# A change to a kernel

A Trainium2 kernel in raw Bass. Each change is traced through the code before it is run; then its result is given, and at the end why.

## The inputs

From the reference program:

~~~python
kernel_name = 'mk_perceiver_d1_seqx_r4_9ce5fa'
~~~

The reference program's inputs, by name, type and shape:

~~~text
x: float32 [2, 256, 256]
ctx_1024: float32 [2, 4096, 256]
L0_xattn_Wq: float32 [256, 1024]
L0_xattn_bq: float32 [1024]
L0_xattn_Wk: float32 [256, 1024]
L0_xattn_bk: float32 [1024]
L0_xattn_Wv: float32 [256, 1024]
L0_xattn_bv: float32 [1024]
L0_xattn_Wo: float32 [1024, 256]
L0_xattn_bo: float32 [256]
L0_attn_W_q: float32 [256, 256]
L0_attn_W_k: float32 [256, 256]
L0_attn_W_v: float32 [256, 256]
L0_attn_W_o: float32 [256, 256]
L0_attn_W_down_kv: float32 [256, 64]
L0_attn_W_up_k: float32 [64, 256]
L0_attn_W_up_v: float32 [64, 256]
L0_ffn_w_gate: float32 [704, 256]
L0_ffn_w_up: float32 [704, 256]
L0_ffn_w_down: float32 [256, 704]
~~~

## The kernel

This version passes the check below. Parts that the changes do not touch are left out, as marked.

~~~python
from contextlib import ExitStack
import concourse.bass as bass
from concourse import mybir
ALU = mybir.AluOpType
ACT = mybir.ActivationFunctionType
AX = mybir.AxisListType
F32 = mybir.dt.float32
F32R = mybir.dt.float32r
P = 128
class Tail:
    def __init__(self, st, nc, ctxT_hi, ctxT_lo, D, DL, F, S, B, H):
        KT, QT, FT = D // P, S // P, (F + P - 1) // P
        room = 2 * ctxT_hi.shape[1] * ctxT_hi.shape[2]
        def take(name, shape):
# ... lines 15 to 19 left out
            return st.enter_context(nc.sbuf_tensor(name, [P] + shape, F32))
# ... lines 21 to 23 left out
        self.win = take("ff_win", [2, FT, D])
# ... lines 25 to 30 left out
        self.kT, self.v, self.qT = take("sa_kT", [KT, B * S]), take("sa_v", [B * QT, D]), take("sa_qT", [KT, B * S])
# ... lines 32 to 36 left out
        sem = lambda name: st.enter_context(nc.semaphore(name))
# ... lines 38 to 40 left out
        self.decay_ok, self.kv_ok = sem("sa_decay_ok"), sem("sa_kv_ok")
        self.kvT_ps, self.kvT_ok, self.wc_ps, self.wc_ok = (sem(n) for n in ("sa_kvT_ps", "sa_kvT_ok", "sa_wc_ps",
                                                                              "sa_wc_ok"))
def perceiver_layer(nc, x, ctx, Wq, bq, Wk, bk, Wv, bv, Wo, bo, W_q, W_k, W_v, W_o, W_down_kv, W_up_k, W_up_v, w_gate,
                    w_up, w_down, out):
    B, S, D = x.shape
    DL, F = W_down_kv.shape[1], w_gate.shape[0]
    CTX = ctx.shape[1]
    KT = D // P
    HD = 64
    H = Wq.shape[1] // HD
    QT = S // P
    CH = 1024
    NCH = CTX // CH
    PIECE = 512
    NP = CTX // PIECE
    GH = 4
    GD = GH * HD
# ... lines 59 to 62 left out
    LEAD = 4
    KPP = PIECE // P
    TB = CH // (2 * P)
    KRING = 2
    VRING = 7
    ORING = 5
    PRING = 3
    SCALE = float(HD) ** -0.5
    EPS = 1e-5
    FIRST = 4
# ... lines 73 to 90 left out
    with ExitStack() as st:
        def sem(name):
            return st.enter_context(nc.semaphore(name))
        ident = st.enter_context(nc.sbuf_tensor("ident", [P, P], F32))
        y = st.enter_context(nc.sbuf_tensor("y", [P, R, D], F32))
        with nc.sbuf_tensor("ctxT_hi", [P, KT, CTX], F32R) as ctxT_hi, nc.sbuf_tensor("ctxT_lo", [P, KT, CTX], F32R) as ctxT_lo:
            pass
        tail = Tail(st, nc, ctxT_hi, ctxT_lo, D, DL, F, S, B, H)
        own = ExitStack()
        def ps(name, shape):
            return own.enter_context(nc.psum_tensor(name, shape, F32))
        def tile(name, shape, dt=F32):
            return own.enter_context(nc.sbuf_tensor(name, shape, dt))
        psS = ps("psS", [P, QT, CH])
        psT = ps("psT", [P, 2, 512])
        psO = ps("psO", [P, 512])
        psW = ps("psW", [P, 512])
        kT = tile("kT", [P, KRING, 2, 2, PIECE], F32R)
# ... lines 109 to 112 left out
        prob = tile("prob", [P, 3, CH])
        pT_hi = tile("pT_hi", [P, PRING, 512], F32R)
        pT_lo = tile("pT_lo", [P, PRING, 512], F32R)
        oT = tile("oT", [P, GH // 2, ORING, S])
        olow = tile("olow", [HD, S])
        wraw = tile("wraw", [P, 2, KT, GD])
        wo = tile("wo", [P, 2, D])
        wk_s = tile("wk_s", [P, 2, KT, GD], F32R)
        wv_s = tile("wv_s", [P, 2, KT, GD], F32R)
        wq_s = tile("wq_s", [P, 2, KT, GD], F32R)
        qraw = tile("qraw", [P, 2, S])
        q_hi = tile("q_hi", [P, 2, 2, S], F32R)
        q_lo = tile("q_lo", [P, 2, 2, S], F32R)
        xnT_hi = tile("xnT_hi", [P, KT, B * S], F32R)
        xnT_lo = tile("xnT_lo", [P, KT, B * S], F32R)
# ... lines 128 to 137 left out
        oweighed = tile("oweighed", [P, NCH, 2 * HD])
        on = tile("on", [P, QT, GD])
        o2T = oweighed[:, :, :].rearrange("p (t c) d -> p t (c d)", t=2)
        bkT = tile("bkT", [P, H // 2])
        bvT = tile("bvT", [P, H // 2])
        bqT = tile("bqT", [P, H // 2])
# ... lines 144 to 147 left out
        s_bn = tile("sa_bn", [P, 6])
        s_mv = tile("sa_mv", [P, R, 2])
        lv, lw, lt, lr = (tile(f"sa_l{i}", [P, R]) for i in range(4))
        s_eps = tile("sa_eps", [P, 1])
# ... lines 152 to 159 stand in the diff
                  oweighed[:, :, :].rearrange("p a d -> p (a d)")]
        s_x, s_bias = sem("s_x"), sem("s_bias")
        staged = [sem(f"staged{i}") for i in range(FIRST)]
        cst_in = sem("cst_in")
        raw_k, raw_v, raw_q, wo_in = sem("raw_k"), sem("raw_v"), sem("raw_q"), sem("wo_in")
        ident_ok, const_ok, bq8_ok = sem("ident_ok"), sem("const_ok"), sem("bq8_ok")
        ln_step, sd_ok, xn_ok, xnT_ps, xnT_h, xnT_l = (sem(f"ln{i}") for i in range(6))
        prep_ps, prep_h, prep_l = sem("prep_ps"), sem("prep_h"), sem("prep_l")
        k_ps, kraw_ok, khi_ok, k_split = sem("k_ps"), sem("kraw_ok"), sem("khi_ok"), sem("k_split")
# ... lines 169 to 174 stand in the diff
            sem(i) for i in ("negM_ok", "dif_ok", "edif_ok", "le_ok", "L_ok", "rL_ok", "wts_ok"))
        post_ps, comb = sem("post_ps"), sem("comb")
        o2_ps, o2_ok, y_ps, y_ok = sem("o2_ps"), sem("o2_ok"), sem("y_ps"), sem("y_ok")
        olow_ok = sem("olow_ok")
        bo_in, bo_ok, part = sem("bo_in"), sem("bo_ok"), sem("part")
        def wait(eng, s, val):
            if val > 0:
                eng.wait_ge(s, val)
# ... lines 183 to 190 left out
        def unit_at(u):
            piece = u // KT % NP
            return u % KT, slice(piece * PIECE, (piece + 1) * PIECE)
        def visit_first(n):
# ... lines 195 to 206 stand in the diff
        def late(name, shape):
            return st.enter_context(nc.sbuf_tensor(name, [P] + shape, F32))
        def kept(name, tiles, taken):
            size = 0
# ... lines 211 to 220 left out
        sw, wc, wu, hm, decay, win, wdn = tail.w, tail.wc, tail.wu[0:DL, :, :], tail.hm[:, :], tail.decay[:, :, :], tail.win, tail.wdn
        w_in, wg_in, wu_in, wd_in, masks = tail.w_in, tail.wg_in, tail.wu_in, tail.wd_in, tail.masks
        decay_ok, wc_ok = tail.decay_ok, tail.wc_ok
        s_xnT, latT, s_kT, s_v, s_qT, s_t = tail.xnT, tail.latT[0:DL, :], tail.kT, tail.v, tail.qT, tail.t
# ... lines 225 to 252 left out
        wq, wp, wt_ps, wt_ok = sem("ff_wq"), sem("ff_wp"), sem("ff_wt_ps"), sem("ff_wt_ok")
        fstat_ok, root, fxn_ok = sem("ff_stat"), sem("ff_root"), sem("ff_xnok")
        guess_ok = sem("ff_guess")
        first_v, first_p, chain, fsd_ok = (sem(n) for n in ("ff_first_v", "ff_first_p", "ff_chain", "ff_sdok"))
        xt_ps, xt_ok = sem("ff_xt_ps"), sem("ff_xt_ok")
        gate_ps, up_ps, eg_ok, gu_free = sem("ff_gate"), sem("ff_up"), sem("ff_eg"), sem("ff_gufree")
        hT_more = sem("ff_hTmore")
        hT_ps, hT_ok, d_ps, res_ok, stored = (sem(n) for n in ("ff_hTps", "ff_hTok", "ff_dps", "ff_res", "ff_out"))
        eps_ok = sem("sa_eps_ok")
        x1_ok, stat_ok, lguess, lroot, sxn_ok = (sem(f"sa_{i}") for i in ("x1", "stat", "lguess", "lroot", "xnok"))
        proj_ps, proj_ok = sem("sa_proj_ps"), sem("sa_proj_ok")
        qm_ok, qm_more, top_ok, ninth = sem("sa_qm_ok"), sem("sa_qm_more"), sem("sa_top_ok"), sem("ff_ninth")
        ss_ok, smax_ok, sexp_ok = sem("sa_s_ok"), sem("sa_max"), sem("sa_exp")
        st_ok, pT_ok, sav_ok = sem("sa_t"), sem("sa_pTok"), sem("sa_av")
        rl_ok, on_ok, turned, oT_ok, out_ps = (sem(n) for n in ("sa_rlok", "sa_on", "sa_turned", "sa_oTok", "sa_out_ps"))
# ... lines 268 to 305 left out
        @block.sync
        def _(sp):
            rows = lambda w, g: w.rearrange("(t p) n -> p t n", p=P)[:, :, cols(g)]
            def load_k(g):
# ... lines 310 to 324 stand in the diff
                if u > KT * FIRST:
                    wait(sp, prep_ps, u)
                if b == 1 and piece == 0:
# ... lines 328 to 343 stand in the diff
                    load_q(g + 1)
                    load_v(g + 1)
                if g == 0:
                    load_piece(0, 5)
                    load_piece(0, 6)
                    load_k(1)
                    load_piece(0, 7)
                    wait(sp, prep_ps, KT * NP)
                    sp.dma_start(cst[:, 0, :], bo.rearrange("(o n) -> o n", o=1).to_broadcast([P, D]))\
                        .then_inc(bo_in, 16)
                elif g == GP // 2 - 1:
                    for piece in range(3):
                        load_piece(1, piece)
                    load_k(g + 1)
                    for piece in range(3, 6):
                        load_piece(1, piece)
                elif g + 1 < GP:
                    load_k(g + 1)
# ... lines 362 to 365 left out
            wait(sp, k_ps, N)
            wait(sp, v_ps, N)
            for i, a in ((0, W_k), (1, W_v)):
                sp.dma_start(tail.w[:, i, :, :], a.rearrange("(t p) n -> p t n", p=P)).then_inc(tail.w_in[i], 16)
            sp.dma_start(tail.wd[:, :, :], W_down_kv.rearrange("(t p) n -> p t n", p=P)).then_inc(tail.w_in[4], 16)
            for i, a in ((2, W_q), (3, W_o)):
                sp.dma_start(tail.w[:, i, :, :], a.rearrange("(t p) n -> p t n", p=P)).then_inc(tail.w_in[i], 16)
            full = F // P * P
            sp.dma_start(tail.wu[0:DL, 0, :], W_up_k).then_inc(tail.w_in[5], 16)
            sp.dma_start(tail.wu[0:DL, 1, :], W_up_v).then_inc(tail.w_in[6], 16)
            wait(sp, tail.zero_ok, 1)
            for i, a, done in ((0, w_gate, tail.wg_in), (1, w_up, tail.wu_in)):
                sp.dma_start(tail.win[:, i, 0:F // P, :], a[0:full, :].rearrange("(j p) d -> p j d", p=P))\
                    .then_inc(done, 16)
                sp.dma_start(tail.win[0:F - full, i, F // P, :], a[full:F, :]).then_inc(done, 16)
            sp.dma_start(tail.wdn[:, :, :], w_down.rearrange("(t p) f -> p t f", p=P)).then_inc(tail.wd_in, 16)
            for r in range(R):
                sp.wait_ge(res_ok, r + 1)
                sp.dma_start(out.rearrange("b (t p) d -> p (b t) d", p=P)[:, r, :], res[:, r, :]).then_inc(stored, 16)
            sp.wait_ge(stored, 16 * R)
        @block.gpsimd
        def _(pool):
            pool.memset(ident[:, :], 0.0).then_inc(const_ok, 1)
            pool.memset(epst[:, :], EPS / SCALE ** 2).then_inc(const_ok, 1)
            pool.memset(s_eps[:, :], EPS).then_inc(eps_ok, 1)
            pool.wait_ge(const_ok, 2)
# ... lines 392 to 407 stand in the diff
                    wait(pool, q_ok, n + 1)
                    pool.tensor_copy(q_hi[other, 1, p, :], qraw[own, p, :]).then_inc(q_ok, 1)
                wait(pool, q_ok, n + 3)
                pool.tensor_tensor(q_lo[:, 0, p, :], qraw[:, p, :], q_hi[:, 0, p, :].bitcast(F32), ALU.subtract)\
                    .then_inc(q_ok, 1)
                for half in range(2):
                    own, other = slice(HD * half, HD * half + HD), slice(HD - HD * half, 2 * HD - HD * half)
                    wait(pool, q_ok, n + 4)
                    pool.tensor_tensor(q_lo[other, 1, p, :], qraw[own, p, :], q_hi[own, 0, p, :].bitcast(F32),
# ... lines 417 to 433 stand in the diff
                    old = m - VRING
                    wait(pool, av_ok, 4 * (old // GH * GH + GH - 1) + old % GH + 1)
                heads = vraw[:, :].rearrange("p (k h d) -> p k h d", k=2, h=GH)
                pool.tensor_copy(v[:, m % VRING, :, :, 0, :], heads).then_inc(v_hi, 1)
                wait(pool, v_hi, m + 1)
                pool.tensor_tensor(v[:, m % VRING, :, :, 1, :], heads, v[:, m % VRING, :, :, 0, :].bitcast(F32),
                                   ALU.subtract).then_inc(v_lo, 1)
                wait(pool, v_lo, m + 1)
            def newton(variance, minus_half, trial, inverse, done, base):
                pool.tensor_scalar(minus_half, variance, -0.5, None, ALU.mult).then_inc(done, 1)
                pool.tensor_scalar(inverse, inverse, GUESS, None, ALU.mult).then_inc(done, 1)
                for i in range(3):
# ... lines 446 to 450 left out
                    pool.tensor_scalar(trial, trial, 1.5, None, ALU.add).then_inc(done, 1)
                    pool.wait_ge(done, base + 5 + 4 * i)
                    pool.tensor_tensor(inverse, inverse, trial, ALU.mult).then_inc(done, 1)
            def input_norm(b):
                rows = slice(QT * b, QT * b + QT)
                pool.wait_ge(lguess, 2 * b + 2)
                newton(lv[:, rows], lw[:, rows], lt[:, rows], lr[:, rows], lroot, ROOT_OPS * b)
                pool.wait_ge(lroot, ROOT_OPS * (b + 1))
                for r in range(QT * b, QT * b + QT):
# ... lines 460 to 471 stand in the diff
                g, k = n // STEPS, n % STEPS
                if g + 1 < GP:
                    if k == 4:
                        wait(pool, q_ps, 2 * (g + 1))
                        split_w(g + 1, 1, wq_s, raw_q, wq_ok)
                    if k in (13, 15):
                        split_q(g + 1, (k - 13) // 2)
                    if k == STEPS - LEAD - 1:
                        wait(pool, k_ps, n + LEAD + 1)
                        split_w(g + 1, 1, wk_s, raw_k, wk_ok)
                        wait(pool, v_ps, n + LEAD + 1)
                        split_w(g + 1, 0, wv_s, raw_v, wv_ok)
                if n == FIRST + KT * FIRST:
                    wait(pool, bo_in, 16)
                    wait(pool, xn_ok, B * QT)
                    pool.tensor_tensor(y[:, :, :], y[:, :, :], cst[:, 0, :].unsqueeze(1).to_broadcast([P, B * QT, D]),
                                       ALU.add).then_inc(bo_ok, 1)
                if n == N - 7:
                    input_norm(0)
                split_piece(n + LEAD)
                split_v(n + LEAD)
# ... lines 493 to 502 left out
            wait(pool, k_ps, N)
            wait(pool, v_ps, N)
            pool.memset(tail.win[:, :, tail.win.shape[2] - 1, :], 0.0).then_inc(tail.zero_ok, 1)
# ... lines 506 to 516 left out
            pool.tensor_tensor(tail.w[:, 0, :, :], tail.w[:, 0, :, :], tail.w[:, 1, :, :], ALU.add).then_inc(tail.kv_ok, 1)
# ... lines 518 to 522 left out
            for c in range(CHUNKS):
# ... lines 524 to 533 left out
                pool.tensor_tensor(a, a, m, ALU.add).then_inc(wp, 1)
                pool.wait_ge(wp, 4 * c + 2)
                pool.tensor_tensor(a, a, m, ALU.subtract).then_inc(wp, 1)
# ... lines 537 to 548 left out
            pool.tensor_tensor(a, a, m, ALU.add).then_inc(first_p, 1)
            pool.wait_ge(first_p, 2)
            pool.tensor_tensor(a, a, m, ALU.subtract).then_inc(first_p, 1)
# ... lines 552 to 558 left out
                                   wamax[:, i, 0:nb].unsqueeze(2).to_broadcast([P, nb, BLOCK]), ALU.mult).then_inc(ninth, 1)
        @block.tensor
        def _(pe):
            mm = pe.matmul
# ... lines 563 to 571 stand in the diff
                        for half in range(2):
                            rows = slice(HD * half, HD * half + HD)
                            last = mm(psS[:, qt, half * PIECE:(half + 1) * PIECE], q[rows, (h + half) % 2, h // 2, qt * P:(qt + 1) * P],
                                      kT[rows, n // 2 % KRING, h % 2, part, :], start=(i == 0), stop=(i == 2))
                    last.then_inc(s_ok, 1)
            def turn(n, t):
# ... lines 578 to 580 left out
                for k in range(2):
                    for qt in range(QT):
                        last = pe.transpose(psT[:, t % 2, k * S + qt * P:k * S + qt * P + P],
                                            prob[:, prob_slot(n, qt), (2 * t + k) * P:(2 * t + k + 1) * P],
                                            ident[:, :])
                last.then_inc(t_ok, 1)
            def values(n, t):
# ... lines 588 to 592 left out
                if h == 0:
                    wait(pe, v_lo, unit + 1)
# ... lines 595 to 601 left out
            def project_k(m, dst):
                g, c, i = place(m)
                if m % STEPS == 0:
                    wait(pe, wk_ok, 2 * g + 2)
                piece = 2 * c + i % 2
                for j, (a, x_) in enumerate(((0, ctxT_hi), (1, ctxT_hi), (0, ctxT_lo))):
                    for kt in range(KT):
                        last = mm(dst, wk_s[:, a, kt, i // 2 * P:(i // 2 + 1) * P],
                                  x_[:, kt, piece * PIECE:(piece + 1) * PIECE],
                                  start=(j == 0 and kt == 0), stop=(j == 2 and kt == KT - 1))
                last.then_inc(k_ps, 1)
            def project_v(m, dst):
                g, c, i = place(m)
                if m % STEPS == 0:
                    wait(pe, wv_ok, 2 * g + 2)
                for k in range(2):
                    keys = slice((c * 8 + 2 * i + k) * P, (c * 8 + 2 * i + k + 1) * P)
                    for j, (a, x_) in enumerate(((0, ctxT_hi), (1, ctxT_hi), (0, ctxT_lo))):
                        for kt in range(KT):
                            last = mm(dst[:, k * GD:(k + 1) * GD], x_[:, kt, keys], wv_s[:, a, kt, :],
                                      start=(j == 0 and kt == 0), stop=(j == 2 and kt == KT - 1))
                last.then_inc(v_ps, 1)
            def project_q(g, p, dst):
                wait(pe, wq_ok, 2 * g + 2)
                b = g // QUADS
                for j, (a, x_) in enumerate(((0, xnT_hi), (1, xnT_hi), (0, xnT_lo))):
                    for kt in range(KT):
                        last = mm(dst, wq_s[:, a, kt, p * P:(p + 1) * P], x_[:, kt, b * S:(b + 1) * S],
                                  start=(j == 0 and kt == 0), stop=(j == 2 and kt == KT - 1))
                last.then_inc(q_ps, 1)
            def turn_ctx(u, src, dst):
                for k in range(KPP):
                    last = pe.transpose(dst[:, k * P:(k + 1) * P], src[:, k, u % KT * P:(u % KT + 1) * P], ident[:, :])
                last.then_inc(prep_ps, 1)
            def post(g, k, dst):
                p, qt = k // QT, k % QT
                wait(pe, oc_ok, STEPS * g + 12 + 2 * p + 2)
                for c in range(NCH):
                    last = pe.transpose(dst[:, c * P:(c + 1) * P], oT[:, p, out_slot(g, c), qt * P:(qt + 1) * P],
                                        ident[:, :])
                last.then_inc(post_ps, 1)
            def turn_o(g):
                wait(pe, comb, 8 * (g + 1))
                for half in range(2):
                    for qt in range(QT):
                        last = pe.transpose(psW[:, half * S + qt * P:half * S + (qt + 1) * P],
                                            on[:, qt, half * P:(half + 1) * P], ident[:, :])
                last.then_inc(o2_ps, 1)
            def project_o(g):
                wait(pe, wo_in, 16 * (g + 1))
                wait(pe, o2_ok, 2 * (g + 1))
                for qt in range(QT):
                    for half in range(2):
                        last = mm(psW[:, qt * D:(qt + 1) * D], o2T[:, half, qt * P:(qt + 1) * P], wo[:, half, :],
# ... lines 656 to 701 stand in the diff
                    wait(pe, vraw_ok, min(n + LEAD, N) - FIRST)
            dims = lambda d: slice(d * P, (d + 1) * P)
            rows_b = lambda b: slice(b * S, (b + 1) * S)
            def idle(dst, count):
                for _ in range(count):
                    mm(dst, ident[:, :], sw[:, 0, 0, :], start=True, stop=True)
            def turn_x(b, dst):
                pe.wait_ge(sxn_ok, QT * (b + 1))
                for kt in range(KT):
                    for j in range(QT):
                        last = pe.transpose(dst[:, kt * S + j * P:kt * S + (j + 1) * P],
                                            s_xn[:, QT * b + j, kt * P:(kt + 1) * P], ident[:, :])
# ... lines 714 to 900 left out
            for n in range(N):
# ... lines 902 to 911 left out
                elif k in (13, 15) and g + 1 < GP:
                    project_q(g + 1, (k - 13) // 2, psW[:, 0:S])
# ... lines 914 to 923 left out
                if n + 1 < N and visit_first(n):
                    scores(n + 1)
                turn(n, 0)
                turn(n, 1)
                if n + LEAD < N:
                    if 1 <= k < 5 and g >= 1:
                        wait(pe, comb, 8 * (g - 1) + 2 * (k - 1) + 1)
                    elif k == 5 and g >= 1:
                        wait(pe, o2_ok, 2 * g)
# ... lines 933 to 939 stand in the diff
                elif n == N - 2:
                    wait(pe, comb, 8 * g + 1)
                    post(g, 1, psW[:, :])
                elif n == N - 1:
                    unit_scores(0)
                turn(n, 2)
                turn(n, 3)
                early = prep_unit(n) is not None
                values(n, 0)
# ... lines 949 to 955 stand in the diff
                elif n == N - 3:
                    pe.wait_ge(proj_ok, projected(0, "lat"))
                    unit_q(0, psW[:, :])
# ... lines 959 to 968 left out
                if u is not None:
                    wait(pe, cst_in, 16 * (u // KT - FIRST + 1))
                    wait(pe, vraw_ok, n + LEAD + 1 - FIRST)
                    turn_ctx(u, cst, psW[:, :])
# ... lines 973 to 1033 left out
        def _(act):
            def exp(n, qt):
                g, c, h = place(n)
                wait(act, max_ok, 2 * n + qt + 1)
                wait(act, t_ok, 4 * n if qt else 4 * (n - 1))
                act.activation(prob[:, prob_slot(n, qt), :], psS[:, qt, :], ACT.Exp,
                               bias=negm[:, g % 2, h, qt, c:c + 1],
                               accum_out=lsum[:, g % 2, h, qt, c:c + 1]).then_inc(exp_ok, 1)
# ... lines 1042 to 1048 stand in the diff
            def v_high(m, src):
                wait(act, v_ps, m + 1)
                act.activation(v[:, m % VRING, :, :, 0, :], src.rearrange("p (k h d) -> p k h d", k=2, h=GH),
                               ACT.Copy).then_inc(v_hi, 1)
# ... lines 1053 to 1064 stand in the diff
                act.activation(ctxT_hi[:, half, keys], src, ACT.Copy).then_inc(prep_h, 1)
            def p_high(n, t):
                i = 4 * n + t
                wait(act, t_ok, i + 1)
                wait(act, av_ok, i - PRING + 1)
                act.activation(pT_hi[:, i % PRING, :], psT[:, t % 2, :], ACT.Copy).then_inc(ph_ok, 1)
            def o_out(g):
                wait(act, o2_ps, g + 1)
                for half in range(2):
                    pair = g % QUADS * 2 + half
                    act.activation(o2T[:, half, :], psW[:, half * S:(half + 1) * S], ACT.Identity,
                                   bias=bvT[:, pair:pair + 1]).then_inc(o2_ok, 1)
            def projected_out(b, kind, src):
                act.wait_ge(proj_ps, projected(b, kind))
                if kind == "lat":
                    act.activation(latT[:, b * S:(b + 1) * S], src[0:DL, 0:S], ACT.Copy).then_inc(proj_ok, 1)
                elif kind == "v":
                    act.activation(s_v[:, QT * b:QT * b + QT, :], src.rearrange("p (a d) -> p a d", a=QT), ACT.Copy)\
# ... lines 1083 to 1087 left out
            def weight_out(n):
# ... lines 1089 to 1096 left out
                elif n % 2 == 0:
                    act.activation(wdT[:, 0:FH, (c - 4) * P:(c - 3) * P],
                                   src[:, 0:FH * P].rearrange("p (j d) -> p j d", j=FH), ACT.Copy).then_inc(wt_ok, 1)
                else:
                    act.activation(wdT[:, FH:FT - 1, (c - 4) * P:(c - 3) * P],
                                   src[:, 0:(FH - 1) * P].rearrange("p (j d) -> p j d", j=FH - 1), ACT.Copy)
                    act.activation(wdT[0:LASTF, FT - 1, (c - 4) * P:(c - 3) * P],
                                   src[0:LASTF, (FH - 1) * P:FH * P], ACT.Copy).then_inc(wt_ok, 1)
            def unit_exp(u):
# ... lines 1106 to 1109 left out
                for qt in range(QT):
                    act.activation(s_p[:, u % 2, qt, :], s_t[:, u % 2, qt, :], ACT.Exp,
                                   bias=s_negm[:, u, qt:qt + 1], accum_out=s_lsum[:, b, qt, h:h + 1])\
                       .then_inc(sexp_ok, 1)
            def unit_turned_out(u):
# ... lines 1115 to 1117 left out
                act.activation(s_pT[:, u % 2, :, :], saT[:, u % 2, :, :], ACT.Copy).then_inc(pT_ok, 1)
# ... lines 1119 to 1123 left out
            def turned_out(b):
                act.wait_ge(turned, b + 1)
                act.activation(s_oT[:, :, b * S:(b + 1) * S], saO[:, b, :, :], ACT.Copy).then_inc(oT_ok, 1)
            def output_out(b):
                act.wait_ge(out_ps, b + 1)
                act.activation(y[:, QT * b:QT * b + QT, :], saO[:, b, :, :], ACT.Copy).then_inc(x1_ok, 1)
            def result_out(r):
                act.wait_ge(d_ps, r + 1)
                act.activation(res[:, r, :], psD[:, r % 2, 0, :], ACT.Copy).then_inc(res_ok, 1)
            def input_out(half):
                act.wait_ge(xt_ps, half + 1)
                act.activation(xqT[:, :, 2 * half * P:(2 * half + 2) * P], saO[:, half, :, :], ACT.Copy).then_inc(xt_ok, 1)
# ... lines 1136 to 1140 left out
            def hidden_out(n):
# ... lines 1142 to 1144 left out
                act.activation(hT[:, n % 2, 0:FH, :].rearrange("p a b -> p (a b)"), psX[:, 0, 0:FH * P],
                               ACT.Copy).then_inc(hT_ok, 1)
                if n < R - 1:
                    act.wait_ge(hT_ps, 2 * n + 2)
                    act.activation(hT[:, n % 2, FH:FT - 1, :].rearrange("p a b -> p (a b)"),
                                   psX[:, 1, 0:(FH - 1) * P], ACT.Copy)
                    act.activation(hT[0:LASTF, n % 2, FT - 1, :], psX[0:LASTF, 1, (FH - 1) * P:FH * P],
                                   ACT.Copy).then_inc(hT_ok, 1)
            def second_root():
                act.wait_ge(fstat_ok, 8)
                act.activation(s_sd[:, 2:4], s_mv[:, 2:4, 1], ACT.Sqrt, bias=s_eps[:, 0:1]).then_inc(fsd_ok, 1)
# ... lines 1156 to 1183 stand in the diff
                if k == 5 and g >= 1:
                    o_out(g - 1)
                elif k in (13, 15) and g + 1 < GP:
                    q_raw(g + 1, (k - 13) // 2, psW[:, 0:S])
                elif n == N - 4:
                    projected_out(0, "x", psW[:, :])
                elif n == N - 3:
                    wait(act, tail.wc_ps, 1)
                    act.activation(tail.wc[:, :, :].rearrange("p t n -> p (t n)"), psW[:, 0:KT * HD], ACT.Copy)\
# ... lines 1193 to 1227 left out
                act.activation(olow[:, :], psO[HD:2 * HD, 0:S], ACT.Copy).then_inc(olow_ok, 1)
# ... lines 1229 to 1280 left out
        def _(dve):
# ... lines 1282 to 1286 left out
            def p_low(n, t):
                i = 4 * n + t
                wait(dve, ph_ok, i + 1)
                dve.tensor_tensor(pT_lo[:, i % PRING, :], psT[:, t % 2, :], pT_hi[:, i % PRING, :].bitcast(F32),
                                  ALU.subtract).then_inc(pl_ok, 1)
            def v_low(m, src):
# ... lines 1293 to 1298 stand in the diff
                dve.tensor_tensor(ctxT_lo[:, half, keys], src, ctxT_hi[:, half, keys].bitcast(F32), ALU.subtract)\
                   .then_inc(prep_l, 1)
            wide = lambda a: a[:, :].unsqueeze(2).to_broadcast([P, GH * QT, NCH])
            def weigh_max(g):
                own = lambda a: flat4(a[:, g % 2, :, :, :])
                wait(dve, max_ok, 2 * STEPS * (g + 1))
                dve.tensor_reduce(negM[:, :], own(negm), AX.X, ALU.min).then_inc(negM_ok, 1)
                wait(dve, negM_ok, g + 1)
                dve.tensor_tensor(flat4(dif[:, :, :, :]), wide(negM), own(negm), ALU.subtract).then_inc(dif_ok, 1)
            def weigh_end(g):
                own = lambda a: flat4(a[:, g % 2, :, :, :])
                wait(dve, edif_ok, g + 1)
                wait(dve, exp_ok, 2 * STEPS * (g + 1))
                dve.tensor_tensor(flat4(le[:, :, :, :]), flat4(edif[:, :, :, :]), own(lsum), ALU.mult).then_inc(le_ok, 1)
                wait(dve, le_ok, g + 1)
                dve.tensor_reduce(L[:, :], flat4(le[:, :, :, :]), AX.X, ALU.add).then_inc(L_ok, 1)
# ... lines 1315 to 1320 left out
            def head_max(h):
                own = negm[:, last_group % 2, h, :, :]
                wait(dve, max_ok, 2 * (STEPS * last_group + 12 + h) + 2)
                dve.tensor_reduce(negM[:, QT * h:QT * h + QT], own, AX.X, ALU.min).then_inc(negM_ok, 1)
                wait(dve, negM_ok, GP + h)
                dve.tensor_tensor(dif[:, h, :, :], negM[:, QT * h:QT * h + QT].unsqueeze(2).to_broadcast([P, QT, NCH]),
                                  own, ALU.subtract).then_inc(dif_ok, 1)
            def head_end(h):
# ... lines 1329 to 1334 left out
                dve.tensor_reduce(L[:, pair], le[:, h, :, :], AX.X, ALU.add).then_inc(L_ok, 1)
# ... lines 1336 to 1348 left out
            def weigh_out(g, k, src):
# ... lines 1350 to 1356 left out
                for a in range(2):
                    own = slice(HD * a, HD * a + HD)
# ... lines 1359 to 1361 left out
            def add_out(g, k):
# ... lines 1363 to 1366 left out
                dve.tensor_reduce(on[:, qt, p * P:(p + 1) * P], oweighed[:, :, :].rearrange("p c d -> p d c"), AX.X,
                                  ALU.add).then_inc(comb, 1)
            def add_y(g):
# ... lines 1370 to 1373 left out
                rows = y[:, b * QT:(b + 1) * QT, :].rearrange("p q d -> p (q d)")
                dve.tensor_tensor(rows, psW[:, :], rows, ALU.add).then_inc(y_ok, 1)
            I32 = mybir.dt.int32
            def quantize(op, src, a, m, amax, rs, done):
# ... lines 1378 to 1397 left out
                elif op == 7:
                    dve.tensor_tensor(a, a, m, ALU.add).then_inc(done, 1)
                elif op == 8:
                    dve.tensor_tensor(a, a, m, ALU.subtract).then_inc(done, 1)
# ... lines 1402 to 1485 left out
            def guess(variance, shifted, inverse, done, base):
                dve.tensor_scalar(shifted, variance, EPS, None, ALU.add).then_inc(done, 1)
# ... lines 1488 to 1490 left out
            def input_guess(b):
                rows = slice(QT * b, QT * b + QT)
                wait(dve, stat_ok, 2 * QT * (b + 1))
                guess(s_mv[:, rows, 1], lv[:, rows], lr[:, rows], lguess, 2 * b)
# ... lines 1495 to 1500 left out
            dve.wait_ge(sd_ok, 1)
            dve.reciprocal(sd[:, :], sd[:, :]).then_inc(sd_ok, 1)
            dve.wait_ge(sd_ok, 2)
# ... lines 1504 to 1527 stand in the diff
                    maximum(n + 1, 0)
                if 1 <= k < 5 and g >= 1:
                    weigh_out(g - 1, k - 1, psW[:, :])
# ... lines 1531 to 1636 left out
~~~

## The check

Each version is built for the chip and then run in the instruction-level simulator with its race detector on. The run must end, and the outputs must be finite and agree with the reference within bounds. A version can fail by a data race, a semaphore race, a deadlock, NaN or inf, wrong values, a read of memory that it has not written, or a refusal by the build. The simulator fills memory that was never written with NaN and refuses most reads of bytes that still belong to an earlier tile.

## Change 1, to the kernel above

~~~diff
--- before.py
+++ after.py
@@ -152,8 +152,8 @@
         s_xn = cst
         own.close()
         xn = prob[:, 0, :].rearrange("p (b d) -> p b d", d=D)[:, 0:B * QT, :]
-        staging = [oT[:, i, 0:KPP, :] if i < 2 else prob[:, i - 1, :].rearrange("p (k d) -> p k d", k=KPP)
-                   for i in range(FIRST)]
+        staging = [oT[:, i, 0:KPP, :] for i in range(2)] + [
+            tail.win[:, 0, 0:KPP, :], prob[:, 2, :].rearrange("p (k d) -> p k d", k=KPP)]
         bank_S = [psS[:, a, i:i + 512] for a in range(QT) for i in (0, 512)]
         bank_T = [psT[:, i, :] for i in range(2)]
         raw_of = [kraw[:, 0, :], kraw[:, 1, :], on[:, :, :].rearrange("p a d -> p (a d)"),
@@ -169,6 +169,8 @@
         v_ps, v_hi, v_lo, vraw_ok = sem("v_ps"), sem("v_hi"), sem("v_lo"), sem("vraw_ok")
         wk_ok, wv_ok, wq_ok = sem("wk_ok"), sem("wv_ok"), sem("wq_ok")
         q_ps, qraw_ok, q_ok = sem("q_ps"), sem("qraw_ok"), sem("q_ok")
+        second_h, second_l, pair0_h, pair0_l = (sem(i) for i in ("second_h", "second_l", "pair0_h", "pair0_l"))
+        wq_first_in = sem("wq_first_in")
         s_ok, max_ok, exp_ok = sem("s_ok"), sem("max_ok"), sem("exp_ok")
         t_ok, ph_ok, pl_ok, av_ok, oc_ok = (sem(i) for i in ("t_ok", "ph_ok", "pl_ok", "av_ok", "oc_ok"))
         negM_ok, dif_ok, edif_ok, le_ok, L_ok, rL_ok, wts_ok = (
@@ -195,12 +197,18 @@
             g, k = n // STEPS, n % STEPS
             visit = (g >= 1 and 1 <= k <= 6) or (g + 1 < GP and k in (13, 15))
             return visit and prep_unit(n - 1) is None
+        def pieces_split(m):
+            return 4 * (m if m >= 1 else m + 1)
+        def pairs_split(g, p):
+            return 6 * (2 * g + p)
         def prob_slot(n, qt):
             return (2 * n + qt) % 3
         def out_slot(g, c):
             return (NCH * g + c) % ORING
         ctx_t = ctx.rearrange("b (n t p) d -> b n p t d", t=KPP, p=P)
         cols = lambda g: slice(g % QUADS * GD, (g % QUADS + 1) * GD)
+        khi_second = pT_hi[:, 0, :]
+        wq_first = wo[:, :, :]
         flat4 = lambda a: a.rearrange("p h q c -> p (h q) c")
         def ps_late(name, shape):
             return st.enter_context(nc.psum_tensor(name, shape, F32))
@@ -310,15 +318,15 @@
                 wait(sp, wq_ok, 2 * (g + 1) if g else 0)
                 sp.dma_start(wraw[:, 1, :, :], rows(Wk, g)).then_inc(raw_k, 16)
             def load_q(g):
-                wait(sp, wk_ok, 2 * max(g, 1))
-                if g == 1:
-                    wait(sp, wq_ok, 2)
+                wait(sp, wk_ok, 2 * g)
                 sp.dma_start(wraw[:, 1, :, :], rows(Wq, g)).then_inc(raw_q, 16)
             def load_v(g):
                 wait(sp, wv_ok, 2 * g)
                 sp.dma_start(wraw[:, 0, :, :], rows(Wv, g)).then_inc(raw_v, 16)
             def load_wo(g):
                 wait(sp, y_ps, g)
+                if g == 0:
+                    wait(sp, wq_ok, 2)
                 sp.dma_start(wo[:, :, :], Wo.rearrange("(g t p) n -> g p t n", t=2, p=P)[g % QUADS]).then_inc(wo_in, 16)
             def load_piece(b, piece):
                 u = KT * (b * NP + piece)
@@ -328,16 +336,16 @@
                     wait(sp, bo_ok, 1)
                 sp.dma_start(cst[:, :, :], ctx_t[b, piece]).then_inc(cst_in, 16)
             sp.dma_start(y[:, :, :], x.rearrange("b (t p) d -> p (b t) d", p=P)).then_inc(s_x, 16)
+            load_k(0)
             for i in range(2):
                 sp.dma_start(staging[i], ctx_t[0, i]).then_inc(staged[i], 16)
-            load_k(0)
+            sp.dma_start(wq_first, rows(Wq, 0)).then_inc(wq_first_in, 16)
             load_v(0)
             for dst, src in ((bkT, bk), (bvT, bv), (bqT, bq)):
                 sp.dma_start(dst[:, :], src.rearrange("(a p) -> p a", p=P), allow_slow_non_contiguous=True)\
                     .then_inc(s_bias, 16)
             for i in range(2, FIRST):
                 sp.dma_start(staging[i], ctx_t[0, i]).then_inc(staged[i], 16)
-            load_q(0)
             load_piece(0, 4)
             for g in range(GP):
                 if g + 1 < GP:
@@ -392,16 +400,21 @@
             pool.affine_select(out=ident[:, :], in_=ident[:, :], compare_op=ALU.not_equal, fill=1.0, base=0,
                                pattern=[[-1, P]], channel_multiplier=1).then_inc(ident_ok, 1)
             def split_w(g, slot, w_s, raw, done):
-                wait(pool, raw, 16 * (g + 1))
-                src = wraw[:, slot, :, :]
+                if raw is not raw_q:
+                    wait(pool, raw, 16 * (g + 1))
+                elif g:
+                    wait(pool, raw_q, 16 * g)
+                else:
+                    wait(pool, wq_first_in, 16)
+                src = wraw[:, slot, :, :] if g or w_s is not wq_s else wq_first
                 pool.tensor_copy(w_s[:, 0, :, :], src).then_inc(done, 1)
                 wait(pool, done, 2 * g + 1)
                 pool.tensor_tensor(w_s[:, 1, :, :], src, w_s[:, 0, :, :].bitcast(F32), ALU.subtract)\
                     .then_inc(done, 1)
                 wait(pool, done, 2 * g + 2)
             def split_q(g, p):
-                n = 6 * (2 * g + p)
-                wait(pool, qraw_ok, 2 * g + p + 1)
+                n = pairs_split(g, p) - 6
+                wait(pool, qraw_ok, 2 * g + p)
                 pool.tensor_copy(q_hi[:, 0, p, :], qraw[:, p, :]).then_inc(q_ok, 1)
                 for half in range(2):
                     own, other = slice(HD * half, HD * half + HD), slice(HD - HD * half, 2 * HD - HD * half)
@@ -417,17 +430,17 @@
                                        ALU.subtract).then_inc(q_ok, 1)
                 wait(pool, q_ok, n + 6)
             def split_piece(m):
-                wait(pool, kraw_ok, m + 1)
+                wait(pool, kraw_ok, m if m else 1)
                 raw = raw_of[m] if m < FIRST else kraw[:, m % 2, :]
                 pool.tensor_copy(khi[:, :], raw).then_inc(khi_ok, 1)
-                wait(pool, khi_ok, m + 1)
+                wait(pool, khi_ok, m if m else 1)
                 half = slice(HD * (m % 2), HD * (m % 2) + HD)
                 for h in range(2):
                     own = slice(HD * h, HD * h + HD)
                     pool.tensor_copy(kT[half, m // 2 % KRING, h, 0, :], raw[own, :]).then_inc(k_split, 1)
                     pool.tensor_tensor(kT[half, m // 2 % KRING, h, 1, :], raw[own, :], khi[own, :].bitcast(F32),
                                        ALU.subtract).then_inc(k_split, 1)
-                wait(pool, k_split, 4 * m + 4)
+                wait(pool, k_split, pieces_split(m))
             def split_v(m):
                 wait(pool, vraw_ok, m + 1 - FIRST)
                 if m >= VRING:
@@ -460,12 +473,10 @@
                     pool.tensor_scalar(s_xn[:, r, :], y[:, r, :], s_mv[:, r, 0:1], lr[:, r:r + 1], ALU.subtract, ALU.mult)\
                         .then_inc(sxn_ok, 1)
             split_w(0, 1, wk_s, raw_k, wk_ok)
+            split_w(0, 1, wq_s, raw_q, wq_ok)
             split_w(0, 0, wv_s, raw_v, wv_ok)
             split_piece(0)
-            split_piece(1)
-            split_w(0, 1, wq_s, raw_q, wq_ok)
-            for p in range(2):
-                split_q(0, p)
+            split_q(0, 1)
             split_piece(2)
             split_piece(3)
             for n in range(N - LEAD):
@@ -563,9 +574,14 @@
             def scores(n):
                 g, c, h = place(n)
                 if n % 2 == 0:
-                    wait(pe, k_split, 4 * (n + 2))
+                    wait(pe, k_split, pieces_split(n + 1))
+                if n == 0:
+                    wait(pe, second_h, 3)
+                    wait(pe, second_l, 2)
+                    wait(pe, pair0_h, 3)
+                    wait(pe, pair0_l, 3)
                 if c == 0:
-                    wait(pe, q_ok, 6 * (2 * g + h // 2 + 1))
+                    wait(pe, q_ok, pairs_split(g, h // 2))
                 for qt in range(QT):
                     wait(pe, exp_ok, 2 * (n - 1) + qt + 1)
                     for i, (q, part) in enumerate(((q_hi, 0), (q_lo, 0), (q_hi, 1))):
@@ -656,46 +672,43 @@
                                   start=(half == 0), stop=(half == 1))
                 last.then_inc(y_ps, 1)
             pe.wait_ge(ident_ok, 1)
+            for u in range(4):
+                if u % KT == 0:
+                    pe.wait_ge(staged[u // KT], 16)
+                turn_ctx(u, staging[u // KT], bank_S[u])
             pe.wait_ge(xn_ok, B * QT)
             for kt in range(KT):
                 for r in range(B * QT):
-                    last = pe.transpose(bank_S[kt][:, r * P:(r + 1) * P], xn[:, r, kt * P:(kt + 1) * P], ident[:, :])
+                    last = pe.transpose(bank_T[kt][:, r * P:(r + 1) * P], xn[:, r, kt * P:(kt + 1) * P], ident[:, :])
                 last.then_inc(xnT_ps, 1)
-            for u in range(4):
+            pe.wait_ge(prep_l, 2)
+            project_k(0, psO[:, :])
+            pe.wait_ge(prep_l, 4)
+            project_k(1, psW[:, :])
+            pe.wait_ge(xnT_l, KT)
+            project_q(0, 0, bank_S[0][:, 0:S])
+            project_v(0, bank_S[2])
+            project_q(0, 1, bank_S[1][:, 0:S])
+            project_v(1, bank_S[3])
+            pe.wait_ge(kraw_ok, 1)
+            project_k(2, psO[:, :])
+            pe.wait_ge(qraw_ok, 1)
+            pe.wait_ge(v_lo, 2)
+            scores(0)
+            project_v(2, bank_T[0])
+            project_k(3, psW[:, :])
+            project_v(3, bank_T[1])
+            for u in range(4, 8):
                 if u % KT == 0:
                     pe.wait_ge(staged[u // KT], 16)
-                turn_ctx(u, staging[u // KT], (bank_S[2], bank_S[3], bank_T[0], bank_T[1])[u])
-            pe.wait_ge(prep_l, 2)
-            project_k(0, psO[:, :])
-            project_v(0, psW[:, :])
-            pe.wait_ge(prep_l, 4)
-            pe.wait_ge(xnT_l, KT)
-            project_k(1, bank_S[0])
-            project_v(1, bank_S[1])
-            pe.wait_ge(staged[2], 16)
-            for u in range(4, 6):
-                turn_ctx(u, staging[2], bank_T[u % 2])
-            project_k(2, bank_S[2])
-            project_v(2, bank_S[3])
-            pe.wait_ge(kraw_ok, 1)
-            project_q(0, 0, psO[:, 0:S])
-            pe.wait_ge(v_lo, 1)
-            project_q(0, 1, psW[:, 0:S])
-            pe.wait_ge(kraw_ok, 2)
-            project_k(3, bank_S[0])
-            pe.wait_ge(v_lo, 2)
-            project_v(3, bank_S[1])
-            pe.wait_ge(staged[3], 16)
-            for u in range(6, 8):
-                pe.wait_ge(prep_l, u - 1)
-                turn_ctx(u, staging[3], bank_T[u % 2])
-            pe.wait_ge(kraw_ok, 4)
-            pe.wait_ge(v_lo, 4)
-            scores(0)
-            pe.wait_ge(prep_l, 8)
+                if u < 6:
+                    pe.wait_ge(v_lo, u - 1)
+                else:
+                    pe.wait_ge(kraw_ok, u - 4)
+                turn_ctx(u, staging[u // KT], (bank_T[0], bank_T[1], psO[:, :], psW[:, :])[u - 4])
             def bank_free(n):
                 if n == 0:
-                    pe.wait_ge(qraw_ok, 2)
+                    pe.wait_ge(prep_l, 8)
                 elif prep_unit(n - 1) is not None:
                     wait(pe, prep_l, prep_unit(n - 1) + 1)
                 else:
@@ -933,7 +946,7 @@
                     elif k == 6 and g >= 1:
                         wait(pe, y_ok, g)
                     elif k in (13, 15) and g + 1 < GP:
-                        wait(pe, qraw_ok, 2 * (g + 1) + (k - 13) // 2 + 1)
+                        wait(pe, qraw_ok, 2 * (g + 1) + (k - 13) // 2)
                     project_k(n + LEAD, psW[:, :])
                 elif n == N - 3:
                     project_lat(0, psW[:, :])
@@ -949,7 +962,7 @@
                 if not early:
                     values(n, 1)
                 if n + LEAD < N:
-                    wait(pe, kraw_ok, n + LEAD + 1)
+                    wait(pe, kraw_ok, n + LEAD)
                     project_v(n + LEAD, psW[:, :])
                 elif n == N - 4:
                     turn_kv()
@@ -1042,7 +1055,7 @@
             def k_raw(m, src):
                 wait(act, k_ps, m + 1)
                 if m >= FIRST:
-                    wait(act, k_split, 4 * (m - 1))
+                    wait(act, k_split, pieces_split(m - 2))
                 dst = raw_of[m] if m < FIRST else kraw[:, m % 2, :]
                 pair = m // STEPS % QUADS * 2 + m % GH // 2
                 act.activation(dst, src, ACT.Identity, bias=bkT[:, pair:pair + 1]).then_inc(kraw_ok, 1)
@@ -1053,12 +1066,26 @@
             def q_raw(g, p, src):
                 pair = g % QUADS * 2 + p
                 wait(act, q_ps, 2 * g + p + 1)
-                wait(act, q_ok, 6 * (2 * (g - 1) + p + 1))
+                wait(act, q_ok, pairs_split(g - 1, p))
                 act.activation(qraw[:, p, :], src, ACT.Identity, bias=bqT[:, pair:pair + 1]).then_inc(qraw_ok, 1)
             def v_copy(m, src):
                 wait(act, v_ps, m + 1)
                 wait(act, v_lo, m)
                 act.activation(vraw[:, :], src, ACT.Copy).then_inc(vraw_ok, 1)
+            def second_piece_high():
+                wait(act, k_ps, 2)
+                act.activation(khi_second, psW[:, :], ACT.Identity, bias=bkT[:, 0:1]).then_inc(second_h, 1)
+                for h in range(2):
+                    own = slice(HD * h, HD * h + HD)
+                    act.activation(kT[HD:2 * HD, 0, h, 0, :], psW[own, :], ACT.Identity, bias=bkT[own, 0:1])\
+                        .then_inc(second_h, 1)
+            def first_pair_high():
+                wait(act, q_ps, 1)
+                act.activation(q_hi[:, 0, 0, :], bank_S[0][:, 0:S], ACT.Identity, bias=bqT[:, 0:1]).then_inc(pair0_h, 1)
+                for half in range(2):
+                    own, other = slice(HD * half, HD * half + HD), slice(HD - HD * half, 2 * HD - HD * half)
+                    act.activation(q_hi[other, 1, 0, :], bank_S[0][own, 0:S], ACT.Identity, bias=bqT[own, 0:1])\
+                        .then_inc(pair0_h, 1)
             def prep_high(u, src):
                 half, keys = unit_at(u)
                 wait(act, prep_ps, u + 1)
@@ -1156,28 +1183,26 @@
             act.wait_ge(ln_step, 2 * B * QT)
             act.wait_ge(const_ok, 2)
             act.activation(sd[:, :], mv[:, :, 1], ACT.Sqrt, scale=SCALE ** -2, bias=epst[:, 0:1]).then_inc(sd_ok, 1)
+            for u in range(4):
+                prep_high(u, bank_S[u])
             for kt in range(KT):
                 act.wait_ge(xnT_ps, kt + 1)
-                act.activation(xnT_hi[:, kt, :], bank_S[kt], ACT.Copy).then_inc(xnT_h, 1)
-            for u in range(4):
-                prep_high(u, (bank_S[2], bank_S[3], bank_T[0], bank_T[1])[u])
+                act.activation(xnT_hi[:, kt, :], bank_T[kt], ACT.Copy).then_inc(xnT_h, 1)
             act.wait_ge(bq8_ok, 1)
             k_raw(0, psO[:, :])
-            v_high(0, psW[:, :])
-            k_raw(1, bank_S[0])
-            v_high(1, bank_S[1])
-            for u in range(4, 6):
-                prep_high(u, bank_T[u % 2])
-            k_raw(2, bank_S[2])
-            v_high(2, bank_S[3])
-            for p in range(2):
-                q_raw(0, p, (psO, psW)[p][:, 0:S])
-            v_high(3, bank_S[1])
-            for u in range(6, 8):
-                prep_high(u, bank_T[u % 2])
-            k_raw(3, bank_S[0])
+            second_piece_high()
+            first_pair_high()
+            v_high(0, bank_S[2])
+            q_raw(0, 1, bank_S[1][:, 0:S])
+            v_high(1, bank_S[3])
+            k_raw(2, psO[:, :])
             for qt in range(QT):
                 exp(0, qt)
+            v_high(2, bank_T[0])
+            k_raw(3, psW[:, :])
+            v_high(3, bank_T[1])
+            for u in range(4, 8):
+                prep_high(u, (bank_T[0], bank_T[1], psO[:, :], psW[:, :])[u - 4])
             for n in range(N):
                 g, k = n // STEPS, n % STEPS
                 c, h = k // GH, k % GH
@@ -1293,6 +1318,20 @@
                 wait(dve, v_hi, m + 1)
                 dve.tensor_tensor(v[:, m % VRING, :, :, 1, :], src.rearrange("p (k h d) -> p k h d", k=2, h=GH),
                                   v[:, m % VRING, :, :, 0, :].bitcast(F32), ALU.subtract).then_inc(v_lo, 1)
+            def second_piece_low():
+                for h in range(2):
+                    own = slice(HD * h, HD * h + HD)
+                    wait(dve, second_h, 1)
+                    dve.scalar_tensor_tensor(kT[HD:2 * HD, 0, h, 1, :], psW[own, :], bkT[own, 0:1],
+                                             khi_second[own, :].bitcast(F32), ALU.add, ALU.subtract).then_inc(second_l, 1)
+            def first_pair_low():
+                wait(dve, pair0_h, 3)
+                dve.scalar_tensor_tensor(q_lo[:, 0, 0, :], bank_S[0][:, 0:S], bqT[:, 0:1], q_hi[:, 0, 0, :].bitcast(F32),
+                                         ALU.add, ALU.subtract).then_inc(pair0_l, 1)
+                for half in range(2):
+                    own, other = slice(HD * half, HD * half + HD), slice(HD - HD * half, 2 * HD - HD * half)
+                    dve.scalar_tensor_tensor(q_lo[other, 1, 0, :], bank_S[0][own, 0:S], bqT[own, 0:1],
+                                             q_hi[own, 0, 0, :].bitcast(F32), ALU.add, ALU.subtract).then_inc(pair0_l, 1)
             def prep_low(u, src):
                 half, keys = unit_at(u)
                 wait(dve, prep_h, u + 1)
@@ -1504,24 +1543,25 @@
             for r in range(B * QT):
                 dve.tensor_scalar(xn[:, r, :], y[:, r, :], mv[:, r, 0:1], sd[:, r:r + 1], ALU.subtract, ALU.mult)\
                    .then_inc(xn_ok, 1)
+            for u in range(4):
+                prep_low(u, bank_S[u])
             for kt in range(KT):
                 dve.wait_ge(xnT_h, kt + 1)
-                dve.tensor_tensor(xnT_lo[:, kt, :], bank_S[kt], xnT_hi[:, kt, :].bitcast(F32), ALU.subtract)\
+                dve.tensor_tensor(xnT_lo[:, kt, :], bank_T[kt], xnT_hi[:, kt, :].bitcast(F32), ALU.subtract)\
                    .then_inc(xnT_l, 1)
-            for u in range(4):
-                prep_low(u, (bank_S[2], bank_S[3], bank_T[0], bank_T[1])[u])
             dve.wait_ge(s_bias, 16 * 3)
             dve.tensor_scalar(bqT[:, :], bqT[:, :], SCALE, None, ALU.mult).then_inc(bq8_ok, 1)
-            v_low(0, psW[:, :])
-            v_low(1, bank_S[1])
-            for u in range(4, 6):
-                prep_low(u, bank_T[u % 2])
-            v_low(2, bank_S[3])
-            v_low(3, bank_S[1])
-            for u in range(6, 8):
-                prep_low(u, bank_T[u % 2])
+            dve.wait_ge(bq8_ok, 1)
+            second_piece_low()
+            first_pair_low()
+            v_low(0, bank_S[2])
+            v_low(1, bank_S[3])
             for qt in range(QT):
                 maximum(0, qt)
+            v_low(2, bank_T[0])
+            v_low(3, bank_T[1])
+            for u in range(4, 8):
+                prep_low(u, (bank_T[0], bank_T[1], psO[:, :], psW[:, :])[u - 4])
             for n in range(N):
                 g, k = n // STEPS, n % STEPS
                 if n + 1 < N and not visit_first(n):
~~~

### Trace

1. The hunks in order.
 - `staging`: piece 2 moves from prob[1] to `tail.win[:, 0, 0:KPP, :]`; piece 3 stays in prob[2].
 - New semaphores second_h, second_l, pair0_h, pair0_l, wq_first_in.
 - New helpers `pieces_split`, `pairs_split`; aliases `khi_second` = pT_hi slot 0, `wq_first` = wo.
 - SP: load_q(0) goes; Wq group 0 lands in wo; load_wo(0) waits for wq_ok 2.
 - Pool: counts of raw_q, qraw_ok, q_ok, kraw_ok, khi_ok, k_split are shifted; split_piece(1) and split_q(0, 0) go.
 - PE: scores waits change; the start-up is reordered over bank_S, bank_T, psO, psW; `bank_free(0)` waits for prep_l 8; loop waits shift.
 - ACT: `second_piece_high`, `first_pair_high`, new order, shifted waits.
 - DVE: `second_piece_low`, `first_pair_low`, new order.

2. k_split. Split pieces are 0, 2, 3, 4..., each +4. After piece 0 the count is 4, after 2 it is 8, after 3 it is 12. `pieces_split(m)` gives 4, 4, 8, 12. scores(0) waits for 4, scores(2) for 12. k_raw(4) waits for pieces_split(2) = 8; kraw slot 0 was last read by split_piece(0). k_raw(5) waits for 12. For N-1 the count is 4(N-1), and the formula agrees.

3. kraw_ok. k_raw(0) gives 1, k_raw(2) gives 2, k_raw(3) gives 3, so piece m >= 2 gives m. `wait(pool, kraw_ok, m if m else 1)` and `wait(pe, kraw_ok, n + LEAD)` match. khi_ok has the same sequence.

4. q counts. q_raw(0, 1) makes qraw_ok 1, q_raw(1, 0) makes it 2; split_q waits for 2g + p. q_ok: split_q(0, 1) has n = 0 and ends at 6 = pairs_split(0, 1). split_q(1, 0) has n = 6 and ends at 12. scores with h = 2 waits for 6; scores(0) takes pair 0 through pair0_h 3 and pair0_l 3. q_raw(1, 0) waits for 0, and qraw[:, 0] had no earlier user. The first Pool overwrite of q_hi pair 0 comes after project_q(1, 0), which the PE issues after scores(13); the Trainium skill states that matmuls complete in program order.

5. Weights. Does wq_first hold Wq before its read? `wait(pool, wq_first_in, 16)` precedes it. [P, 2, 256] fits rows(Wq, 0). load_wo(0) waits for wq_ok 2, so wo is not overwritten early, and that wait needs only earlier DMAs. load_q(1) waits for wk_ok 2, the last reader of wraw slot 1. raw_q is first incremented by load_q(1), and the wait is 16·g = 16. load_k(1) waits for wq_ok 4, produced at n = 4; no cycle shows.

6. Staging. Slots prob[0] and prob[1] are now written by exp(0, 0) and exp(0, 1) before units 4 to 7 are turned. Piece 2 is out of prob[1]; piece 3 in prob[2] meets its first writer exp(1, 0), behind scores(1), behind turn_ctx(7). xn in prob[0] is transposed before scores(0). Does win overlap ctxT columns of pieces 0 to 2? The lines that fix its address (15 to 23) are left out, so this is not decided.

7. PE banks at the start. Units 0 to 3 use bank_S, xn uses bank_T. `pe.wait_ge(prep_l, 4)` frees bank_S and `xnT_l, KT` frees bank_T. project_k(2) on psO follows kraw_ok 1. scores(0) on all of bank_S follows pair0_h/pair0_l (S[0]), qraw_ok 1 (S[1]) and v_lo 2 (S[2], S[3]). project_k(3) on psW follows second_h 3 and second_l 2 inside scores(0). Units 4, 5 wait for v_lo 3, 4; units 6, 7 for kraw_ok 2, 3. Later use of psT, psO, psW rests on bank_free(0), whose call is in left-out lines.

8. Deadlock. scores(0) needs k_split 4 (k_raw(0), Pool), second and pair0 counts, qraw_ok 1, v_lo 2. ACT order k_raw(0), second, pair, v_high(0), q_raw(0, 1), v_high(1), k_raw(2) needs only PE work issued before scores(0). DVE order gives second_l, pair0_l, v_lo 2 before maximum(0). No cycle.

9. `second_piece_high`. Three ACT instructions read psW: the whole bank to khi_second, then psW[0:64], then psW[64:128], each +1 on second_h. The target kT[64:128, 0, h, 0] is where split_piece(1) wrote. khi_second is overwritten only by p_high(0, 0), after scores(0) waited for second_l 2. Biases: bkT is loaded behind bq8_ok 1, itself behind s_bias 48.

10. `second_piece_low`. The wait is `wait(dve, second_h, 1)` in both trips of the loop. Operands are legal: one PSUM input, one SBUF input, a [P, 1] scalar. The data in khi_second is complete at count 1, so the value is right. Does something else use psW then? At count 1 only the first ACT instruction has finished. The second, reading psW[0:64], is next on ACT with no wait. DVE, past bq8_ok and xnT_lo, is released by the same count and reads psW[0:64] in trip h = 0. The two reads share bank psW and quadrants 0 and 1, and no semaphore orders them. In trip h = 1 DVE reads psW[64:128] with second_h 3 still not awaited.

11. Is read against read harmless? The Trainium skill's page on PSUM says no: ScalarE and VectorE reading one bank and quadrant at once raise PSUM_COLLISION and mostly return wrong data. Contrast `first_pair_low`, which waits for pair0_h 3, the end of all ACT reads of bank_S[0], though its data too would be mostly ready sooner. v_low, p_low and prep_low likewise wait for the last ACT reader of their bank. Only the second piece is open.

12. Does an earlier wait of DVE or ACT close it? DVE waits for bq8_ok 1 beforehand, and k_ps 2 gates ACT. Neither separates ACT reads 2 and 3 from the DVE reads. The gap stays.

13. `first_pair_low`: q_lo[other, 1] reads q_hi[own, 0], written by ACT before pair0_h 3. Closed. maximum and exp of n = 0 are ordered by max_ok per qt, each qt on its own banks.

14. Weighing. All shifted counts agree, and no deadlock or unwritten operand appears in the printed lines. The one fault is the unordered ACT and DVE access to bank psW in the second piece, on the common schedule, since one increment releases DVE while ACT goes on to its next read with no wait. What remains uncertain is whether the detector flags two reads, and the address of win. Forecast: a PSUM bank conflict between ScalarE and VectorE on psW during the start-up.

Verdict before the run: it fails with a data race (chance of passing: 32 in 100).

### Result

The version failed with a data race.

~~~text
PsumBankConflict: PSUM bank conflict (core 0): DVE READ(psW) and the earlier Activation READ(psW) both use PSUM bank 7, partitions 0-31, and nothing orders them: the earlier instruction is Activation instruction #10 and engine DVE is only synchronized with Activation instructions through #9.
Prior Instruction I-13857 : ACT Activation out=[dt.float32r@kT_set+262144:[[4096, 64], [1, 512]]] in=[dt.float32@psW_set:[[512, 64], [1, 512]], dt.float32@bkT_set:[[8, 64], [1, 1]], 1, 0] func=ActivationFunctionType.Identity  update:S[second_h]++1
Current Instruction I-17873 : DVE TensorScalarPtr wait:S[second_h]>=1 out=[dt.float32r@kT_set+262656:[[4096, 64], [1, 512]]] in=[dt.float32@psW_set:[[512, 64], [1, 512]], dt.float32@bkT_set:[[8, 64], [1, 1]], dt.float32@pT_hi_set:[[1536, 64], [1, 512]]] op0=AluOpType.add reverse0=False op1=AluOpType.subtract reverse1=False apply_transpose=False is_tensor_scalar_addr=False is_scalar_tensor_tensor=True is_tensor_tensor_scan=False negate_second_output=False  update:S[second_l]++1
~~~

## Trying a fix

Step 10 found it. Prior instruction I-13857 is the second ACT read in `second_piece_high`, and I-17873 is the DVE trip h = 0, released at `second_h` 1. Raising that wait to 3 orders DVE behind every ACT read of psW, as `first_pair_low` already does.

~~~diff
--- before.py
+++ after.py
@@ -1322,5 +1322,5 @@
                 for h in range(2):
                     own = slice(HD * h, HD * h + HD)
-                    wait(dve, second_h, 1)
+                    wait(dve, second_h, 3)
                     dve.scalar_tensor_tensor(kT[HD:2 * HD, 0, h, 1, :], psW[own, :], bkT[own, 0:1],
                                              khi_second[own, :].bitcast(F32), ALU.add, ALU.subtract).then_inc(second_l, 1)
~~~

`second_h` reaches exactly 3 in `second_piece_high`, and ACT gets there after `k_ps` 2 alone, without needing anything from `second_l`. So the wait closes both trips on psW and adds no cycle. `scores(0)` already holds the next PE write of psW behind both counts. What remains open is a fault that the first one hid: the address of `tail.win`, or a bank or count in a left-out line. These weigh less than the closed gap. Chance of passing: 80 in 100.

The patched version passed the check.

The run confirms that the wait was the whole failure in the simulator; the patched version was not run on a chip. The patch cures the fault and gives up an overlap: trip h = 0 shares no quadrant with ACT's third read, so count 2 would do there. "every ACT read of psW" holds only for the three in `second_piece_high`, since `k_raw(3, psW[:, :])` reads it later. "after `k_ps` 2 alone" omits `bq8_ok`, which DVE increments first.

## Why change 1 failed

The rule that decides is on the Trainium skill's PSUM page: two engines must be kept apart by bank and quadrant, reads included. A ready operand does not make the bank free. Before the change, piece 1 had one ACT read, `k_raw(1, bank_S[0])`, and Pool split its SBUF copy. A chip is exposed too: overlap is likely, as one increment releases DVE while ACT moves on.

The trace in hindsight. The forecast was right, and by the real cause. Steps 10 and 11 decided it, and both hold. The result settles step 14's doubt whether the checker flags two reads. The patched version differs from the failing one only in that wait, so step 6's open question about where win lies, which rested on left-out lines, is closed as far as the simulator sees. So is step 7's reliance on the unseen call of `bank_free(0)`. Neither is settled for the chip.

To carry over. Order any two engines' accesses to one PSUM bank and quadrant, reads included. Where one engine makes several in a row and another engine follows, the follower's wait must cover the last of them in any shared quadrant, not only the one that produces its operand.
